# A change to a kernel

A Trainium2 kernel in Tile. Each change is traced through the code before it is run; then its result is given, and at the end why.

## The inputs

From the reference program:

~~~python
kernel_name = 'mk_xattn_ffn_d1_seqx_r4_2eec75'
~~~

The reference program's inputs, by name, type and shape:

~~~text
x: float32 [32, 128, 512]
ctx_2048: float32 [32, 128, 512]
L0_xattn_Wq: float32 [128, 128]
L0_xattn_bq: float32 [128]
L0_xattn_Wk: float32 [128, 128]
L0_xattn_bk: float32 [128]
L0_xattn_Wv: float32 [128, 128]
L0_xattn_bv: float32 [128]
L0_xattn_Wo: float32 [128, 128]
L0_xattn_bo: float32 [128]
L0_ffn_w_gate: float32 [2048, 512]
L0_ffn_w_up: float32 [2048, 512]
L0_ffn_w_down: float32 [512, 2048]
~~~

## The kernel

This version passes the check below. Parts that the changes do not touch are left out, as marked.

~~~python
import heapq
from contextlib import ExitStack
import numpy as np
import concourse.bass as bass
import concourse.tile as tile
from concourse import mybir
from concourse._compat import with_exitstack
F32 = mybir.dt.float32
FR = mybir.dt.float32r
BF = mybir.dt.bfloat16
F8 = mybir.dt.float8e4
AF = mybir.ActivationFunctionType
ALU = mybir.AluOpType
AX = mybir.AxisListType
PSUM = bass.MemoryType.PSUM
DRAM = bass.MemoryType.DRAM
MAGIC = 12582912.0
EPS = 1e-5
CFG = {
    "a": 17509.3,
    "a2": 9932.1,
    "a3": 18519.2,
# ... lines 23 to 56 left out
RINGS = {
    "xt": 2, "ct": 2, "cv": 2, "ln": 1, "R": 1, "RR": 1, "X": 1, "va": 3, "xd": 3, "qk": 4,
    "pS": 1, "pT": 1, "P": 5, "pa": 1, "U": 2, "N": 1, "xr": 1, "RB": 1, "x1": 4, "l2": 1,
    "xq": 1, "xqT": 2, "pf": 3, "z0": 2, "z1": 1, "hl": 2, "y": 1, "yq": 2, "ot": 1,
}
class Plan:
    LAT = {"pe": 0.2, "act": 0.2, "dve": 0.15, "pool": 0.15, "sp": 0.0}
    TABLE = 1.28
    DMA = (0.45, 0.65, 1.3)
    TURN = 0.1
    COLD = 0.1
    MODE = {"full": 0, "fast": 0, "half": 1, "cols": 2}
    def __init__(self, nc, rings, cfg):
        self.nc = nc
        self.free = dict.fromkeys(("pe", "act", "dve", "pool", "sp", "dma"), 0.0)
        self.port = {"dve": 0.0, "pool": 0.0}
        self.slots = {k: [0.0] * n for k, n in rings.items()}
        self.marks = {}
        self.tasks = []
        self.cfg = cfg
        self.now = 0.0
        self.done = 0.0
        self.eng = None
        self.table = None
        self.mode = 0
        self.locked = False
        self.tail = 0
    def put(self, ring, n=1):
        for _ in range(n):
            heapq.heappush(self.slots[ring], self.now)
    def mark(self, *key):
        self.marks[key] = self.now
    def add(self, name, gen):
        self.tasks.append([self.cfg[name], 0.0, None, gen, name, 0.0, None, 0.0])
    def step(self, t):
        self.now = max(t[1], t[7] + self.LAT[t[6]]) if t[6] else t[1]
# ... lines 93 to 123 left out
    def start(self, t, e):
        r = t[2]
        s = max(t[1], self.free[e])
        if t[6]:
            s = max(s, t[7] + (self.LAT[t[6]] if t[6] != e else 0.0))
        k = r[2] if len(r) > 2 else None
        if e == "pe":
            turn = self.MODE[k or "full"] != self.mode
            if turn:
                s = max(s, self.free[e] + self.TURN)
            if k in ("half", "fast") and (turn or s > self.free[e] + 0.1):
                s += self.COLD
        elif e == "pool":
            s = max(s, self.port["dve"])
        elif k == "port":
            s = max(s, self.port["pool"])
        return s
    def run(self):
        for t in list(self.tasks):
# ... lines 143 to 195 left out
):
    nc = tc.nc
    NB, C, T = x.shape
    NI = wgt.shape[1] // 128
    const = ctx.enter_context(tc.tile_pool(name="const", bufs=1))
    wts = ctx.enter_context(tc.tile_pool(name="wts", bufs=1))
    xp = ctx.enter_context(tc.tile_pool(name="xp", bufs=2))
    rp = ctx.enter_context(tc.tile_pool(name="rp", bufs=1))
    sp = ctx.enter_context(tc.tile_pool(name="sp", bufs=1))
    pp = ctx.enter_context(tc.tile_pool(name="pp", bufs=RINGS["P"]))
    op = ctx.enter_context(tc.tile_pool(name="op", bufs=1))
    sm = ctx.enter_context(tc.tile_pool(name="sm", bufs=2))
    fp = ctx.enter_context(tc.tile_pool(name="fp", bufs=1))
    ch = ctx.enter_context(tc.tile_pool(name="ch", bufs=2))
    x1p = ctx.enter_context(tc.tile_pool(name="x1p", bufs=RINGS["x1"]))
    dr = ctx.enter_context(tc.tile_pool(name="dr", bufs=3, space=DRAM))
    ps_s = ctx.enter_context(tc.tile_pool(name="ps_s", bufs=1, space=PSUM))
    ps_t = ctx.enter_context(tc.tile_pool(name="ps_t", bufs=1, space=PSUM))
    ps_a = ctx.enter_context(tc.tile_pool(name="ps_a", bufs=1, space=PSUM))
    ps_f = ctx.enter_context(tc.tile_pool(name="ps_f", bufs=3, space=PSUM))
    MHALF = const.tile([128, 1], F32, name="MHALF")
    nc.vector.memset(MHALF, -0.5)
    ones = const.tile([128, 128], F32, name="ones")
    nc.vector.memset(ones, 1.0)
    MAG = const.tile([128, 1], F32, name="MAG")
    nc.vector.memset(MAG, MAGIC)
    NMAG = const.tile([128, 1], F32, name="NMAG")
    nc.vector.memset(NMAG, -MAGIC)
    zeros = const.tile([128, 1], F32, name="zeros")
    nc.vector.memset(zeros, 0.0)
    vas = []
    for i in range(3):
        va = const.tile([128, 4, 8, 32], F32, name=f"va{i}")
        nc.gpsimd.memset(va[:, :, :, 16:32], 1.0)
        vas.append(va)
    qss = [sp.tile([128, 2, T], FR, name=f"qs{i}") for i in range(4)]
    kss = [sp.tile([128, 2, T], FR, name=f"ks{i}") for i in range(4)]
    CW = const.tile([128, 387], F32, name="CW")
    WQ, WK, WVT, BRP, MASK = CW[:, 0:128], CW[:, 128:256], CW[:, 256:384], CW[:, 384:386], CW[:, 386:387]
    CM = const.tile([128, 386], F32, name="CM")
    EYE, WOT, HADF, BVO = CM[:, 0:128], CM[:, 128:256], CM[:, 256:384], CM[:, 384:386]
    ROPE = const.tile([128, 2, T], F32, name="ROPE")
    COS, SIN = ROPE[:, 0, :], ROPE[:, 1, :]
    HAD = const.tile([128, 128], FR, name="HAD")
    BO = const.tile([128, 1], F32, name="BO")
    E = {"pe": nc.tensor, "act": nc.scalar, "dve": nc.vector, "pool": nc.gpsimd}
    WGQ = wts.tile([128, 4, NI * 128], F8, name="WGQ")
    WUQ = wts.tile([128, 4, NI * 128], F8, name="WUQ")
    WDQ = wts.tile([128, NI, 512], F8, name="WDQ")
    SW = const.tile([128, 3], F32, name="SW")
    p = Plan(nc, RINGS, CFG)
    p.tail = NB - 2
    st = [dict() for _ in range(NB)]
    NU = 2 * NB
    def s_const():
        for t, src, k in ((CW, cw, "cw"), (ROPE, rope, "rope"), (CM, cm, "cm")):
            yield "dma", 1.4 if k == "rope" else 0.6
            nc.sync.dma_start(out=t, in_=src)
            p.marks[(k,)] = p.done
        yield "on", "cm"
        yield "act", 0.2
# ... lines 257 to 260 left out
        pb = ps_f.tile([128, 512], F32, name="pf")
        nc.tensor.matmul(pb[:, 0:1], WOT, BVO[:, 0:1], start=True, stop=True)
        yield "dve", 0.1
        nc.vector.tensor_tensor(BO, pb[:, 0:1], BVO[:, 1:2], ALU.add)
        p.put("pf")
        p.mark("bo")
    def s_init():
        yield "on", "cw"
        z = zeros[:, :, None].to_broadcast([128, 2, T])
        for i in range(4):
            yield ("dve", "pool"), (1.13, 1.4), "port"
            E[p.eng].tensor_scalar(kss[i], z, MASK, None, ALU.add)
            p.mark("ks", i)
    SC = const.tile([128, 3], F32, name="SC")
    acc = const.tile([128, 12], F32, name="acc")
    srcs = [
        (wgt.rearrange("(k p) i -> k p i", p=128), WGQ),
        (wut.rearrange("(k p) i -> k p i", p=128), WUQ),
        (wdt.rearrange("(k j p) i -> k p j i", p=128, j=4), WDQ.rearrange("p (k j) i -> p k (j i)", k=4)),
    ]
    WT = {}
    WR = ("z0", "z1", "z0", "y")
    def s_w():
        for n in range(24):
            m, k = divmod(n % 12, 4)
            src = srcs[m][0][k]
            yield "get", WR[n % 4]
            yield "dma", 2.9
            w = fp.tile([128, 2048], F32, name=WR[n % 4], bufs=2 if WR[n % 4] == "z0" else 1)
            nc.sync.dma_start(out=w.rearrange("p (j i) -> p j i", j=4) if m == 2 else w, in_=src)
            WT[n] = w
            p.marks["w", n] = p.done
            p.now = p.done - 2.9
    def s_w1():
# ... lines 295 to 305 left out
        pw = ps_f.tile([128, 512], F32, name="pf")
# ... lines 307 to 315 left out
    def s_w2():
        yield "on", "sw"
        for n in range(12, 24):
            m, k = divmod(n % 12, 4)
            yield "on", "w", n
            yield ("pool", "dve"), (2.7, 1.25)
            w = WT[n]
            E[p.eng].tensor_scalar(w, w, SC[:, m : m + 1], MAGIC, ALU.mult, ALU.add)
            p.mark("w2", n)
    def s_w3():
        for n in range(12, 24):
            yield "on", "w2", n
            yield "dve", 1.2
            w = WT[n]
            nc.vector.tensor_scalar(w, w, MAGIC - 1.0, MAGIC + 1.0, ALU.max, ALU.min)
            p.mark("w3", n)
    def s_w4():
        for n in range(12, 24):
            m, k = divmod(n % 12, 4)
            yield "on", "w3", n
            yield "act", 1.95
            nc.scalar.activation(srcs[m][1][:, k, :], WT.pop(n), AF.Identity, bias=NMAG, saturate=False)
            p.put(WR[n % 4])
            if k == 3:
                p.mark("wr", m)
    def ln_stats(src, g):
        yield "dve", 0.6
        bs = sm.tile([128, 6], F32, name=g + "bs")
        nc.vector.bn_stats(bs, src)
        yield "dve", 0.08
        mv = sm.tile([128, 2], F32, name=g + "mv")
        nc.vector.bn_aggr(mv, bs)
        yield "dve", 0.14
        r = sm.tile([128, 1], F32, name=g + "rstd")
        nc.vector.tensor_scalar(r, mv[:, 1:2], EPS, None, ALU.add)
        yield "pool", 0.52
        r2 = sm.tile([128, 1], F32, name=g + "rstd2")
        nc.gpsimd.tensor_tensor(r2, r, MHALF, ALU.pow)
        yield "dve", 0.2
        nm = sm.tile([128, 1], F32, name=g + "nm")
        nc.vector.tensor_scalar(nm, mv[:, 0:1], r2, -1.0, ALU.mult, ALU.mult)
        return nm, r2
    def s_load():
        for b in range(NB):
# ... lines 360 to 365 left out
            s["x"] = xp.tile([128, T], F32, name="xt")
            nc.sync.dma_start(out=s["x"], in_=x[b])
            yield "dma", 0.73
            s["c"] = xp.tile([128, T], F32, name="ct")
            nc.sync.dma_start(out=s["c"], in_=cx[b])
            p.marks["ld", b] = p.done
    def proj(ps, r, ct, ln):
        for dh in range(2):
            w = bass.ds(64 * r + 32 * dh, 32)
            nc.tensor.matmul(ps[64 * dh + 32 : 64 * dh + 64, :], WK[:, w], ct, start=True, stop=True)
            nc.tensor.matmul(ps[64 * dh : 64 * dh + 32, :], WQ[:, w], ln, start=True, stop=True)
    def s_a():
        for b in range(NB):
# ... lines 379 to 384 left out
            yield "act", 0.59
            ln = xp.tile([128, T], F32, name="ln", bufs=1)
            nc.scalar.activation(ln, xt, AF.Identity, bias=nm, scale=r)
            p.put("xt")
            s["ln"] = ln
            p.mark("ln", b)
    def s_a2():
        for b in range(NB):
# ... lines 393 to 398 left out
            yield "get", "pf"
            yield "pe", 0.98, "cols"
            pr = ps_f.tile([128, 512], F32, name="pf")
            proj(pr, 0, ct, ln)
            yield "get", "R"
            yield "act", 0.585
            R = rp.tile([128, T], F32, name="R")
            nc.scalar.activation(R, pr, AF.Identity, bias=BRP[:, 0:1])
            p.put("pf")
            yield "get", "RR"
            yield "dma", 0.4, 0.56
            RR = rp.tile([128, T], F32, name="RR")
            nc.sync.dma_start(out=RR[0:64, :], in_=R[64:128, :])
            yield "dma", 0.4, 0.56
            nc.sync.dma_start(out=RR[64:128, :], in_=R[0:64, :])
            p.marks["rr", b] = p.done
            yield "get", "pf"
            yield "pe", 0.98, "cols"
            pq = ps_f.tile([128, 512], F32, name="pf")
            proj(pq, 1, ct, ln)
            p.put("ln")
            p.put("ct")
            yield "get", "X"
            yield "act", 0.585
            X = rp.tile([128, 4, T], FR, name="X")
            nc.scalar.activation(X[:, 1, :], pq, AF.Identity, bias=BRP[:, 1:2])
            yield "dve", 0.66
            nc.vector.scalar_tensor_tensor(
                X[:, 3, :], pq, BRP[:, 1:2], X[:, 1, :].bitcast(F32), ALU.add, ALU.subtract
            )
            p.put("pf")
# ... lines 430 to 432 left out
            xd = s["xd"] = dr.tile([8, 128, T], FR, name="xd")
# ... lines 434 to 439 left out
    def s_v():
        for b in range(NB):
# ... lines 442 to 446 left out
            yield "get", "pf"
            yield "pe", 0.94
            pv = ps_f.tile([128, 512], F32, name="pf")
            for kt in range(4):
                nc.tensor.matmul(
                    pv[:, bass.ts(kt, 128)], ct[:, bass.ts(kt, 128)], WVT, start=True, stop=True
                )
            p.put("cv")
            yield "get", "va"
            yield "act", 0.48
            nc.scalar.copy(
                vas[b % 3].rearrange("p k h d -> p (k h) d")[:, :, 0:16],
                pv.rearrange("p (kh d) -> p kh d", d=16),
            )
            p.put("pf")
            p.mark("va", b)
    def s_a3():
        for b in range(NB):
# ... lines 465 to 467 left out
            R, RR, X = s["R"]
# ... lines 469 to 515 left out
    SQ = {}
    def s_mpe():
        for u in range(NU):
# ... lines 519 to 521 left out
            for n in range(8):
# ... lines 523 to 526 left out
                ps = ps_s.tile([128, 2, 512], F32, name="pS")
# ... lines 528 to 532 left out
    def s_mdve():
        for u in range(NU):
            M = sm.tile([128, 16], F32, name="M")
# ... lines 536 to 545 left out
    def s_mfin():
        for u in range(NU):
# ... lines 548 to 552 left out
            M = SQ.pop(u)
# ... lines 554 to 556 left out
            pm = ps_f.tile([128, 512], F32, name="pf")
            nc.tensor.transpose(pm[0:16, 0:128], M, EYE)
            yield "act", 0.2
            mT = sm.tile([16, 2, 128], FR, name="mT")
# ... lines 561 to 565 left out
            md = dr.tile([2, 4, 512], FR, name="md")
# ... lines 567 to 574 left out
    TQ = {}
    def s_epe():
        for u in range(NU):
# ... lines 578 to 580 left out
            for n in range(8):
# ... lines 582 to 585 left out
                ps = ps_t.tile([128, 2, 512], F32, name="pT")
# ... lines 587 to 592 left out
    def s_eact():
        for u in range(NU):
            for n in range(8):
                yield "at", 0.5 * u + n / 16
                yield "get", "P"
                yield "on", "t", u, n
                yield "act", 0.86, "exp"
                P = pp.tile([128, 2, T], F32, name="P")
                nc.scalar.activation(P, TQ[u, n], AF.Exp, scale=0.25)
                TQ[u, n] = P
                p.put("pT")
                p.mark("p", u, n)
    def s_eav():
        for u in range(NU):
            b, hf = divmod(u, 2)
            va = vas[b % 3]
            yield "on", "va", b
            yield "get", "pa"
            for kt in range(4):
                yield "at", 0.5 * u + kt / 8
                yield "on", "p", u, 2 * kt + 1
                yield "pe", 0.98, "cols"
                if kt == 0:
                    av = ps_a.tile([128, 512], F32, name="pav")
                for t in range(2):
                    P = TQ.pop((u, 2 * kt + t))
                    for e in range(2):
                        h = 2 * t + e
                        nc.tensor.matmul(
                            av[32 * h : 32 * h + 32, :],
                            va[:, kt, 4 * hf + h, :],
                            P[:, e],
                            start=(kt == 0),
                            stop=(kt == 3),
                        )
                p.put("P", 2)
            if hf:
                p.put("va")
            TQ[u] = av
            p.mark("av", u)
    def s_u():
        for u in range(NU):
# ... lines 635 to 639 left out
            if hf == 0:
                st[b]["ud"] = dr.tile([2, 128, T], F32, name="ud")
            U = op.tile([128, T], F32, name="U", bufs=2)
# ... lines 643 to 649 left out
    def s_o():
        for b in range(NB):
# ... lines 652 to 657 left out
            sc = sm.tile([128, 32], F32, name="sc")
# ... lines 659 to 662 left out
            N = op.tile([128, T], F32, name="N")
# ... lines 664 to 666 left out
            xr = op.tile([128, T], F32, name="xr")
# ... lines 668 to 671 left out
            rc = sm.tile([128, 32], F32, name="rc")
            nc.vector.reciprocal(rc, sc)
            yield "dma", 0.1
            rd = dr.tile([8, T], F32, name="rd")
# ... lines 676 to 679 left out
            RB = op.tile([128, T], F32, name="RB")
# ... lines 681 to 692 left out
            po = ps_f.tile([128, 512], F32, name="pf")
# ... lines 694 to 696 left out
            x1 = x1p.tile([128, T], F32, name="x1")
# ... lines 698 to 702 left out
    def s_o2():
        for b in range(NB):
# ... lines 705 to 708 left out
            nm, r = yield from ln_stats(x1, "o")
            yield "get", "l2"
            yield "act", 0.59
            l2 = xp.tile([128, T], F32, name="l2", bufs=1)
            nc.scalar.activation(l2, x1, AF.Identity, bias=nm, scale=r)
            yield "dve", 0.6
            ax = sm.tile([128, 1], F32, name="ax")
            nc.vector.tensor_reduce(ax, l2, AX.X, ALU.max, apply_absolute_value=True)
            yield "dve", 0.08
            nc.vector.tensor_scalar(ax, ax, EPS, 1.0 / 128.0, ALU.max, ALU.mult)
            yield "dve", 0.08
            sx = sm.tile([128, 1], F32, name="sx")
            nc.vector.reciprocal(sx, ax)
            yield "get", "xq"
            yield "dve", 0.35, "port"
            nc.vector.tensor_scalar(l2, l2, sx, MAGIC, ALU.mult, ALU.add)
            yield "dve", 0.34, "port"
            xq = xp.tile([128, T], BF, name="xq", bufs=1)
            nc.vector.tensor_scalar(xq, l2, -MAGIC, 127.0, ALU.add, ALU.min)
            p.put("l2")
            yield "get", "xqT"
            yield "dma", 0.5, 1.23
            xqT = fp.tile([128, 4, 128], BF, name="xqT", bufs=2)
            s["xqT"] = xqT
            nc.sync.dma_start_transpose(out=xqT, in_=xq)
            p.now = p.done
            p.put("xq")
            if b == 0:
                yield "on", "sw"
            yield "dve", 0.2
            tk = sm.tile([128, 1], F32, name="tk", bufs=4)
            nc.vector.tensor_scalar(tk, ax, SW[:, 0:1], None, ALU.mult)
            cu = sm.tile([128, 1], F32, name="cu", bufs=4)
            s["tk"], s["cu"] = tk, cu
            nc.vector.tensor_scalar(cu, ax, SW[:, 1:2], (1.0 / np.sqrt(NI * 128)).item(), ALU.mult, ALU.mult)
            p.mark("o", b)
    def ffn_mm(ps, xqT, W, c):
        for k in range(4):
            nc.tensor.matmul(ps, xqT[:, k, :], W[:, k, bass.ts(c, 512)], start=(k == 0), stop=(k == 3))
    F = {}
    def s_gpe():
        for b in range(NB):
            s = st[b]
            yield "at", b
            yield "on", "o", b
            if b == 0:
                yield "on", "wr", 0
            yield "get", "z0"
            for c in range(4):
                yield "get", "pf"
                yield "pe", 0.864
                F["g", b, c] = ps_f.tile([128, 512], F32, name="pf")
                ffn_mm(F["g", b, c], s["xqT"], WGQ, c)
                p.mark("g", b, c)
            p.mark("gm", b)
    def s_gact():
        for b in range(NB):
            s = st[b]
            yield "at", b
            yield "on", "g", b, 1
            for c in range(4):
                yield "on", "g", b, c
                yield "act", 0.585, "silu", c < 3
                if c == 0:
                    s["z"] = fp.tile([128, 2048], F32, name="z0", bufs=2)
                nc.scalar.activation(s["z"][:, bass.ts(c, 512)], F.pop(("g", b, c)), AF.Silu, scale=s["tk"])
                p.put("pf")
                p.mark("gate", b, c)
    def s_upe():
        for b in range(NB):
            s = st[b]
            yield "at", b
            yield "on", "gm", b
            if b == 0:
                yield "on", "wr", 1
            for c in (0, 2, 1, 3):
                yield "get", "pf"
                yield "pe", 0.864
                F["u", b, c] = ps_f.tile([128, 512], F32, name="pf")
                ffn_mm(F["u", b, c], s["xqT"], WUQ, c)
                p.mark("u", b, c)
            p.put("xqT")
    def s_udve():
        for b in range(NB):
            yield "at", b
            for c in (0, 2, 1, 3):
                yield "on", "gate", b, c
                yield "on", "u", b, c
                yield "dve", 0.602
                zc = st[b]["z"][:, bass.ts(c, 512)]
                nc.vector.tensor_tensor(zc, zc, F.pop(("u", b, c)), ALU.mult)
                p.put("pf")
                p.mark("up", b, c)
    def s_bf(hf):
        for b in range(NB):
            yield "at", b
            yield "on", "up", b, 2
            if hf == 0:
                yield "get", "z1"
                st[b]["z1"] = fp.tile([128, 2048], F32, name="z1")
                p.mark("z1", b)
            else:
                yield "on", "z1", b
            src, dst = st[b]["z"], st[b]["z1"]
            yield "on", "up", b, hf
            yield "on", "up", b, hf + 2
            for i, w in enumerate((1024, 512, 256, 128)):
                n = 1024 // w
                a = src.rearrange("p (n x w) -> p n x w", x=2, w=w)
                d = dst.rearrange("p (n x w) -> p n x w", x=2, w=w)
                if n == 1:
                    u = (slice(None), 0, slice(None), slice(512 * hf, 512 * hf + 512))
                else:
                    u = (slice(None), slice(n // 2 * hf, n // 2 * hf + n // 2), slice(None), slice(None))
                av, dv = a[u], d[u]
                ix = lambda v, k: v[:, k] if n == 1 else v[:, :, k]
                for k, o in enumerate((ALU.add, ALU.subtract)):
                    yield ("pool", "dve"), (1.24, 0.602), "port"
                    E[p.eng].tensor_tensor(ix(dv, k), ix(av, 0), ix(av, 1), o)
                if i == 0:
                    p.mark("b0", b, hf)
                    yield "on", "b0", b, 1 - hf
                src, dst = dst, src
            p.mark("bf", b, hf)
            if hf:
                yield "on", "bf", b, 0
                p.put("z1")
    def s_zt():
        for b in range(NB):
            yield "at", b
            for c in range(4):
                yield "on", "bf", b, c // 2
                yield "get", "hl"
                yield "get", "pf"
                yield "pe", 0.44
                ps = ps_f.tile([128, 4, 128], F32, name="pf")
                for i in range(4):
                    nc.tensor.transpose(ps[:, i, :], st[b]["z"][:, bass.ts(4 * c + i, 128)], EYE)
                F["z", b, c] = ps
                p.mark("zt", b, c)
            p.put("z0")
    def s_hi():
        for b in range(NB):
            yield "at", b
            for c in range(4):
                yield "on", "zt", b, c
                yield "act", 0.48
                t = ch.tile([128, 4, 128], FR, name="hi")
                nc.scalar.copy(t, F["z", b, c])
                F["hi", b, c] = t
                p.mark("hi", b, c)
    def s_lo():
        for b in range(NB):
            yield "at", b
            for c in range(4):
                yield "on", "hi", b, c
                yield "dve", 0.602
                t = ch.tile([128, 4, 128], FR, name="lo")
                nc.vector.tensor_tensor(t, F.pop(("z", b, c)), F["hi", b, c].bitcast(F32), ALU.subtract)
                F["lo", b, c] = t
                p.put("pf")
                p.mark("lo", b, c)
    def s_hm():
        for b in range(NB):
            yield "at", b
            for c in range(4):
                yield "on", "lo", b, c
                if c == 0:
                    yield "get", "y"
                yield "get", "pf"
                yield "pe", 0.47, "fast"
                ps = ps_f.tile([128, 4, 128], F32, name="pf")
                h, t = F.pop(("hi", b, c)), F.pop(("lo", b, c))
                nc.tensor.matmul(ps, HAD, h, start=True, stop=False)
                nc.tensor.matmul(ps, HAD, t, start=False, stop=True)
                F["y", b, c] = ps
                p.put("hl")
                p.mark("hm", b, c)
    def s_yv():
        for b in range(NB):
            yield "at", b
            for c in range(4):
                yield "on", "hm", b, c
                yield "act", 0.48
                if c == 0:
                    st[b]["y"] = fp.tile([128, NI, 128], F32, name="y")
                y = st[b]["y"]
                nc.scalar.copy(y[:, 4 * c : 4 * c + 4], F.pop(("y", b, c)))
                p.put("pf")
                p.mark("yv", b, c)
    def s_am():
        for b in range(NB):
            s = st[b]
            yield "at", b
            for h in range(2):
                yield "on", "yv", b, 2 * h + 1
                yield "dve", 1.88
                if h == 0:
                    ya = sm.tile([128, 2, 128], F32, name="ya", bufs=1)
                nc.vector.tensor_reduce(
                    ya[:, h],
                    s["y"][:, 8 * h : 8 * h + 8].rearrange("p j t -> p t j"),
                    AX.X,
                    ALU.max,
                    apply_absolute_value=True,
                )
            yield "get", "pf"
            yield "pe", 0.12
            ps = ps_f.tile([128, 512], F32, name="pf")
            for h in range(2):
                nc.tensor.transpose(ps[:, bass.ts(h, 128)], ya[:, h], EYE)
            yield "dve", 0.33
            yc = sm.tile([128, 1], F32, name="yc", bufs=3)
            yr = sm.tile([128, 1], F32, name="yr", bufs=3)
            nc.vector.tensor_reduce(yc, ps[:, 0:256], AX.X, ALU.max)
            p.put("pf")
            yield "dve", 0.08
            nc.vector.tensor_scalar(yc, yc, s["cu"], EPS, ALU.mult, ALU.max)
            yield "dve", 0.08
            nc.vector.tensor_scalar(yc, yc, 1.0 / 128.0, None, ALU.mult)
            yield "dve", 0.08
            nc.vector.reciprocal(yr, yc)
            yield "dve", 0.08
            nc.vector.tensor_scalar(yr, yr, s["cu"], None, ALU.mult)
            yield "act", 0.27
            yb = sm.tile([128, 128], F32, name="yb", bufs=1)
            nc.scalar.activation(yb, ones, AF.Identity, scale=yr)
            yield "get", "pf"
            yield "pe", 0.06
            pb = ps_f.tile([128, 512], F32, name="pf")
            nc.tensor.transpose(pb[:, 0:128], yb, EYE)
            yield "act", 0.16
            YB = sm.tile([128, 1, 128], F32, name="YB", bufs=1)
            nc.scalar.copy(YB[:, 0], pb[:, 0:128])
            p.put("pf")
            s["yc"], s["YB"] = yc, YB
            p.mark("had", b)
            yield "dve", 0.08
            nc.vector.tensor_scalar(yc, yc, SW[:, 2:3], None, ALU.mult)
    def s_q():
        for b in range(NB):
            yield "at", b
            yield "on", "had", b
            for hf in range(2):
                yield ("pool", "dve"), (2.33, 1.14), "port"
                y = st[b]["y"][:, 8 * hf : 8 * hf + 8]
                E[p.eng].tensor_tensor(y, y, st[b]["YB"].to_broadcast([128, 8, 128]), ALU.mult)
                p.mark("q", b, hf)
    def s_q1():
        for b in range(NB):
            yield "at", b
            for hf in range(2):
                yield "on", "q", b, hf
                yield "act", 1.05
                y = st[b]["y"][:, 8 * hf : 8 * hf + 8]
                nc.scalar.activation(y, y, AF.Identity, bias=MAG)
                p.mark("q1", b, hf)
    def s_q2():
        for b in range(NB):
            s = st[b]
            yield "at", b
            yield "get", "yq"
            for hf in range(2):
                yield "on", "q1", b, hf
                yield "dve", 0.6, "port"
                if hf == 0:
                    s["yq"] = fp.tile([128, NI, 128], BF, name="yq", bufs=RINGS["yq"])
                w = slice(8 * hf, 8 * hf + 8)
                nc.vector.tensor_scalar(s["yq"][:, w], s["y"][:, w], -MAGIC, 127.0, ALU.add, ALU.min)
                p.mark("yq", b, hf)
            p.put("y")
    def s_dn():
        for b in range(NB):
            s = st[b]
            yield "at", b
            yield "on", "yq", b, 0
            if b == 0:
                yield "on", "wr", 2
            yield "get", "pf"
            ps = ps_f.tile([128, 512], F32, name="pf")
            for g in range(4):
                if g == 2:
                    yield "on", "yq", b, 1
                yield "pe", 0.864
                for j in range(4 * g, 4 * g + 4):
                    nc.tensor.matmul(ps, s["yq"][:, j, :], WDQ[:, j, :], start=(j == 0), stop=(j == NI - 1))
            p.put("yq")
            yield "get", "ot"
            yield "dve", 0.66
            ot = op.tile([128, T], F32, name="ot")
            nc.vector.scalar_tensor_tensor(ot, ps, s["yc"], s["x1"], ALU.mult, ALU.add)
            p.put("pf")
            p.put("x1")
            yield "dma", 0.73
            nc.sync.dma_start(out=out[b], in_=ot)
            p.now = p.done
            p.put("ot")
# ... lines 1006 to 1016 left out
_INS = ["x", "cx", "cw", "cm", "wgt", "wut", "wdt", "rope"]
def _layout(i):
    f = np.float32
    a = {k: np.asarray(v) for k, v in i.items()}
    T = a["x"].shape[2]
    def rows(w, d0):
        w = w.reshape(2, 4, 16, -1)[:, :, d0 : d0 + 8].reshape(2, 4, 2, 4, -1)
        return w.transpose(2, 0, 3, 1, 4).reshape(64, -1)
    r = {"x": a["x"], "cx": a["ctx_2048"]}
    wq, wk = (np.concatenate([rows(a["L0_xattn_W" + n], d) for d in (0, 8)]).T for n in "qk")
    bq, bk = a["L0_xattn_bq"], a["L0_xattn_bk"]
    b = [np.stack([rows(z, d).reshape(2, 32) for z in (bq, bk)], 1).reshape(128) for d in (0, 8)]
    mask = np.zeros((128, 1), f)
    mask[[48, 49, 112, 113]] = -1.0
    r["cw"] = np.concatenate([wq, wk, a["L0_xattn_Wv"].T, np.stack(b, 1), mask], 1)
    h = np.ones((1, 1), f)
    while h.shape[0] < 128:
        h = np.block([[h, h], [h, -h]])
    bvo = np.stack([a["L0_xattn_bv"], a["L0_xattn_bo"]], 1)
    r["cm"] = np.concatenate([np.eye(128, dtype=f), a["L0_xattn_Wo"].T, h, bvo], 1)
    r["wgt"] = a["L0_ffn_w_gate"].T
    r["wut"] = a["L0_ffn_w_up"].T
# ... lines 1039 to 1042 left out
    c8 = np.tile(np.repeat(co, 4, 0), (2, 1))
    s8 = np.tile(np.repeat(si, 4, 0), (2, 1))
    r["rope"] = np.stack([np.tile(c8, (4, 1)), np.concatenate([-s8, -s8, s8, s8], 0)], 1)
    return {k: np.ascontiguousarray(r[k], dtype=f) for k in _INS}
def kernel(**inputs):
    import concourse.bacc as _bacc
    import concourse.tile as _tile
    from concourse.bass_utils import run_bass_kernel_spmd as _run
    arrays = _layout(inputs)
    nc = _bacc.Bacc("TRN2", target_bir_lowering=False, num_devices=1)
    args = [nc.dram_tensor(k, v.shape, F32, kind="ExternalInput").ap() for k, v in arrays.items()]
    args.append(nc.dram_tensor("out", arrays["x"].shape, F32, kind="ExternalOutput").ap())
    with _tile.TileContext(nc) as tc:
        xattn_ffn(tc, *args)
    r = _run(nc, [arrays], core_ids=[0])
    return r.results[0]["out"]
~~~

## The check

Each version is built for the chip and then run in the instruction-level simulator with its race detector on. The run must end, and the outputs must be finite and agree with the reference within bounds. A version can fail by a data race, a semaphore race, a deadlock, NaN or inf, wrong values, a read of memory that it has not written, or a refusal by the build. The simulator fills memory that was never written with NaN and refuses most reads of bytes that still belong to an earlier tile. Tile gives a tile its slot at its first write; tiles of one tag take their slots in the order in which the code first writes them, while other ready work may be reordered; a deadlock over slots is found when the kernel is built.

## Change 1, to the kernel above

~~~diff
--- before.py
+++ after.py
@@ -57,12 +57,12 @@
 RINGS = {
     "xt": 2, "ct": 2, "cv": 2, "ln": 1, "R": 1, "RR": 1, "X": 1, "va": 3, "xd": 3, "qk": 4,
     "pS": 1, "pT": 1, "P": 5, "pa": 1, "U": 2, "N": 1, "xr": 1, "RB": 1, "x1": 4, "l2": 1,
-    "xq": 1, "xqT": 2, "pf": 3, "z0": 2, "z1": 1, "hl": 2, "y": 1, "yq": 2, "ot": 1,
+    "xq": 1, "xqT": 2, "pf": 1, "pg": 1, "z0": 2, "z1": 1, "hl": 1, "y": 1, "yq": 2, "ot": 1,
 }
 class Plan:
-    LAT = {"pe": 0.2, "act": 0.2, "dve": 0.15, "pool": 0.15, "sp": 0.0}
-    TABLE = 1.28
-    DMA = (0.45, 0.65, 1.3)
+    LAT = {"pe": 0.22, "act": 0.16, "dve": 0.15, "pool": 0.15, "sp": 0.0}
+    TABLE = 1.41
+    DMA = (0.45, 0.65, 2.0)
     TURN = 0.1
     COLD = 0.1
     MODE = {"full": 0, "fast": 0, "half": 1, "cols": 2}
@@ -129,10 +129,8 @@
         k = r[2] if len(r) > 2 else None
         if e == "pe":
             turn = self.MODE[k or "full"] != self.mode
-            if turn:
-                s = max(s, self.free[e] + self.TURN)
-            if k in ("half", "fast") and (turn or s > self.free[e] + 0.1):
-                s += self.COLD
+            cold = self.COLD if k in ("half", "fast") else 0.0
+            s = max(s + cold, self.free[e] + (self.TURN + cold if turn else 0.0))
         elif e == "pool":
             s = max(s, self.port["dve"])
         elif k == "port":
@@ -206,13 +204,14 @@
     op = ctx.enter_context(tc.tile_pool(name="op", bufs=1))
     sm = ctx.enter_context(tc.tile_pool(name="sm", bufs=2))
     fp = ctx.enter_context(tc.tile_pool(name="fp", bufs=1))
-    ch = ctx.enter_context(tc.tile_pool(name="ch", bufs=2))
+    ch = ctx.enter_context(tc.tile_pool(name="ch", bufs=RINGS["hl"]))
     x1p = ctx.enter_context(tc.tile_pool(name="x1p", bufs=RINGS["x1"]))
     dr = ctx.enter_context(tc.tile_pool(name="dr", bufs=3, space=DRAM))
     ps_s = ctx.enter_context(tc.tile_pool(name="ps_s", bufs=1, space=PSUM))
     ps_t = ctx.enter_context(tc.tile_pool(name="ps_t", bufs=1, space=PSUM))
     ps_a = ctx.enter_context(tc.tile_pool(name="ps_a", bufs=1, space=PSUM))
-    ps_f = ctx.enter_context(tc.tile_pool(name="ps_f", bufs=3, space=PSUM))
+    ps_g = ctx.enter_context(tc.tile_pool(name="ps_g", bufs=1, space=PSUM))
+    ps_f = ctx.enter_context(tc.tile_pool(name="ps_f", bufs=1, space=PSUM))
     MHALF = const.tile([128, 1], F32, name="MHALF")
     nc.vector.memset(MHALF, -0.5)
     ones = const.tile([128, 128], F32, name="ones")
@@ -221,17 +220,20 @@
     nc.vector.memset(MAG, MAGIC)
     NMAG = const.tile([128, 1], F32, name="NMAG")
     nc.vector.memset(NMAG, -MAGIC)
+    MAG7 = const.tile([128, 1], F32, name="MAG7")
+    nc.vector.memset(MAG7, MAGIC + 127.0)
     zeros = const.tile([128, 1], F32, name="zeros")
     nc.vector.memset(zeros, 0.0)
     vas = []
-    for i in range(3):
+    for i in range(RINGS["va"]):
         va = const.tile([128, 4, 8, 32], F32, name=f"va{i}")
         nc.gpsimd.memset(va[:, :, :, 16:32], 1.0)
         vas.append(va)
     qss = [sp.tile([128, 2, T], FR, name=f"qs{i}") for i in range(4)]
     kss = [sp.tile([128, 2, T], FR, name=f"ks{i}") for i in range(4)]
-    CW = const.tile([128, 387], F32, name="CW")
+    CW = const.tile([128, 388], F32, name="CW")
     WQ, WK, WVT, BRP, MASK = CW[:, 0:128], CW[:, 128:256], CW[:, 256:384], CW[:, 384:386], CW[:, 386:387]
+    NEGC = CW[:, 387:388]
     CM = const.tile([128, 386], F32, name="CM")
     EYE, WOT, HADF, BVO = CM[:, 0:128], CM[:, 128:256], CM[:, 256:384], CM[:, 384:386]
     ROPE = const.tile([128, 2, T], F32, name="ROPE")
@@ -243,6 +245,10 @@
     WUQ = wts.tile([128, 4, NI * 128], F8, name="WUQ")
     WDQ = wts.tile([128, NI, 512], F8, name="WDQ")
     SW = const.tile([128, 3], F32, name="SW")
+    ob = const.tile([128, 1], BF, name="ob")
+    nc.vector.memset(ob, 1.0)
+    NEG = const.tile([2, 128], BF, name="NEG")
+    CS = const.tile([2, 512], BF, name="CS")
     p = Plan(nc, RINGS, CFG)
     p.tail = NB - 2
     st = [dict() for _ in range(NB)]
@@ -266,6 +272,8 @@
         p.mark("bo")
     def s_init():
         yield "on", "cw"
+        yield "dve", 0.2
+        nc.vector.tensor_scalar(NEG, ones[0:2, :], NEGC[0:2], None, ALU.mult)
         z = zeros[:, :, None].to_broadcast([128, 2, T])
         for i in range(4):
             yield ("dve", "pool"), (1.13, 1.4), "port"
@@ -336,8 +344,30 @@
             yield "act", 1.95
             nc.scalar.activation(srcs[m][1][:, k, :], WT.pop(n), AF.Identity, bias=NMAG, saturate=False)
             p.put(WR[n % 4])
-            if k == 3:
+            if k == 3 and m < 2:
                 p.mark("wr", m)
+        yield "get", "y"
+        yield "get", "pf"
+        yield "pe", 3.5
+        pc = ps_f.tile([128, 512], F32, name="pf")
+        for j in range(NI):
+            nc.tensor.matmul(pc[0:1, :], ob, WDQ[:, j, :], start=(j == 0), stop=(j == NI - 1))
+        yield "dve", 0.6
+        w = fp.tile([128, 2048], F32, name="y")
+        ca, cb = w[0:1, 0:512], w[0:1, 512:1024].bitcast(BF).rearrange("p (a f) -> p a f", a=2)
+        nc.vector.tensor_scalar(ca, pc[0:1, :], 1.0 / 64.0, MAGIC, ALU.mult, ALU.add)
+        yield "dve", 0.6, "port"
+        nc.vector.tensor_scalar(cb[:, 0], ca, -MAGIC, None, ALU.add)
+        yield "dve", 0.6, "port"
+        nc.vector.tensor_scalar(ca, ca, -MAGIC, -64.0, ALU.add, ALU.mult)
+        yield "dve", 0.6
+        nc.vector.tensor_tensor(cb[:, 1], pc[0:1, :], ca, ALU.add)
+        p.put("pf")
+        yield "dma", 0.1
+        nc.sync.dma_start(out=CS, in_=cb)
+        p.now = p.done
+        p.put("y")
+        p.mark("wr", 2)
     def ln_stats(src, g):
         yield "dve", 0.6
         bs = sm.tile([128, 6], F32, name=g + "bs")
@@ -382,7 +412,7 @@
             xt = s["x"]
             nm, r = yield from ln_stats(xt, "a")
             yield "get", "ln"
-            yield "act", 0.59
+            yield "act", 0.78
             ln = xp.tile([128, T], F32, name="ln", bufs=1)
             nc.scalar.activation(ln, xt, AF.Identity, bias=nm, scale=r)
             p.put("xt")
@@ -396,11 +426,11 @@
             ct, ln = s["c"], s["ln"]
             if b == 0:
                 yield "on", "cw"
+            yield "get", "R"
             yield "get", "pf"
             yield "pe", 0.98, "cols"
             pr = ps_f.tile([128, 512], F32, name="pf")
             proj(pr, 0, ct, ln)
-            yield "get", "R"
             yield "act", 0.585
             R = rp.tile([128, T], F32, name="R")
             nc.scalar.activation(R, pr, AF.Identity, bias=BRP[:, 0:1])
@@ -412,13 +442,13 @@
             yield "dma", 0.4, 0.56
             nc.sync.dma_start(out=RR[64:128, :], in_=R[0:64, :])
             p.marks["rr", b] = p.done
+            yield "get", "X"
             yield "get", "pf"
             yield "pe", 0.98, "cols"
             pq = ps_f.tile([128, 512], F32, name="pf")
             proj(pq, 1, ct, ln)
             p.put("ln")
             p.put("ct")
-            yield "get", "X"
             yield "act", 0.585
             X = rp.tile([128, 4, T], FR, name="X")
             nc.scalar.activation(X[:, 1, :], pq, AF.Identity, bias=BRP[:, 1:2])
@@ -444,6 +474,7 @@
             ct = st[b]["c"]
             if b == 0:
                 yield "on", "cw"
+            yield "get", "va"
             yield "get", "pf"
             yield "pe", 0.94
             pv = ps_f.tile([128, 512], F32, name="pf")
@@ -452,10 +483,9 @@
                     pv[:, bass.ts(kt, 128)], ct[:, bass.ts(kt, 128)], WVT, start=True, stop=True
                 )
             p.put("cv")
-            yield "get", "va"
             yield "act", 0.48
             nc.scalar.copy(
-                vas[b % 3].rearrange("p k h d -> p (k h) d")[:, :, 0:16],
+                vas[b % RINGS["va"]].rearrange("p k h d -> p (k h) d")[:, :, 0:16],
                 pv.rearrange("p (kh d) -> p kh d", d=16),
             )
             p.put("pf")
@@ -596,7 +626,7 @@
                 yield "at", 0.5 * u + n / 16
                 yield "get", "P"
                 yield "on", "t", u, n
-                yield "act", 0.86, "exp"
+                yield "act", 0.92, "exp"
                 P = pp.tile([128, 2, T], F32, name="P")
                 nc.scalar.activation(P, TQ[u, n], AF.Exp, scale=0.25)
                 TQ[u, n] = P
@@ -605,7 +635,7 @@
     def s_eav():
         for u in range(NU):
             b, hf = divmod(u, 2)
-            va = vas[b % 3]
+            va = vas[b % RINGS["va"]]
             yield "on", "va", b
             yield "get", "pa"
             for kt in range(4):
@@ -708,7 +738,7 @@
             x1 = s["x1"]
             nm, r = yield from ln_stats(x1, "o")
             yield "get", "l2"
-            yield "act", 0.59
+            yield "act", 0.75
             l2 = xp.tile([128, T], F32, name="l2", bufs=1)
             nc.scalar.activation(l2, x1, AF.Identity, bias=nm, scale=r)
             yield "dve", 0.6
@@ -720,11 +750,14 @@
             sx = sm.tile([128, 1], F32, name="sx")
             nc.vector.reciprocal(sx, ax)
             yield "get", "xq"
-            yield "dve", 0.35, "port"
-            nc.vector.tensor_scalar(l2, l2, sx, MAGIC, ALU.mult, ALU.add)
-            yield "dve", 0.34, "port"
+            yield "get", "pf"
+            yield "act", 0.75
+            w = ps_f.tile([128, 512], F32, name="pf")
+            nc.scalar.activation(w, l2, AF.Identity, bias=MAG, scale=sx)
+            yield "dve", 0.6
             xq = xp.tile([128, T], BF, name="xq", bufs=1)
-            nc.vector.tensor_scalar(xq, l2, -MAGIC, 127.0, ALU.add, ALU.min)
+            nc.vector.tensor_scalar(xq, w, -MAGIC, 127.0, ALU.add, ALU.min)
+            p.put("pf")
             p.put("l2")
             yield "get", "xqT"
             yield "dma", 0.5, 1.23
@@ -735,17 +768,23 @@
             p.put("xq")
             if b == 0:
                 yield "on", "sw"
-            yield "dve", 0.2
+            yield "dve", 0.14
             tk = sm.tile([128, 1], F32, name="tk", bufs=4)
             nc.vector.tensor_scalar(tk, ax, SW[:, 0:1], None, ALU.mult)
+            yield "dve", 0.14
             cu = sm.tile([128, 1], F32, name="cu", bufs=4)
             s["tk"], s["cu"] = tk, cu
             nc.vector.tensor_scalar(cu, ax, SW[:, 1:2], (1.0 / np.sqrt(NI * 128)).item(), ALU.mult, ALU.mult)
             p.mark("o", b)
-    def ffn_mm(ps, xqT, W, c):
-        for k in range(4):
-            nc.tensor.matmul(ps, xqT[:, k, :], W[:, k, bass.ts(c, 512)], start=(k == 0), stop=(k == 3))
+    def ffn_mm(ps, xqT, W, hf):
+        for j in range(2):
+            for k in range(4):
+                nc.tensor.matmul(
+                    ps[:, j], xqT[:, k, :], W[:, k, bass.ts(hf + 2 * j, 512)], start=(k == 0), stop=(k == 3)
+                )
     F = {}
+    def zpair(z, hf):
+        return z.rearrange("p (j h c) -> p h j c", j=2, h=2)[:, hf]
     def s_gpe():
         for b in range(NB):
             s = st[b]
@@ -754,26 +793,25 @@
             if b == 0:
                 yield "on", "wr", 0
             yield "get", "z0"
-            for c in range(4):
-                yield "get", "pf"
-                yield "pe", 0.864
-                F["g", b, c] = ps_f.tile([128, 512], F32, name="pf")
-                ffn_mm(F["g", b, c], s["xqT"], WGQ, c)
-                p.mark("g", b, c)
+            for hf in range(2):
+                yield "get", "pg"
+                yield "pe", 1.73
+                F["g", b, hf] = ps_g.tile([128, 2, 512], F32, name="pg")
+                ffn_mm(F["g", b, hf], s["xqT"], WGQ, hf)
+                p.mark("g", b, hf)
             p.mark("gm", b)
     def s_gact():
         for b in range(NB):
             s = st[b]
             yield "at", b
-            yield "on", "g", b, 1
-            for c in range(4):
-                yield "on", "g", b, c
-                yield "act", 0.585, "silu", c < 3
-                if c == 0:
+            for hf in range(2):
+                yield "on", "g", b, hf
+                yield "act", 0.96, "silu", hf == 0
+                if hf == 0:
                     s["z"] = fp.tile([128, 2048], F32, name="z0", bufs=2)
-                nc.scalar.activation(s["z"][:, bass.ts(c, 512)], F.pop(("g", b, c)), AF.Silu, scale=s["tk"])
-                p.put("pf")
-                p.mark("gate", b, c)
+                nc.scalar.activation(zpair(s["z"], hf), F.pop(("g", b, hf)), AF.Silu, scale=s["tk"])
+                p.put("pg")
+                p.mark("gate", b, hf)
     def s_upe():
         for b in range(NB):
             s = st[b]
@@ -781,28 +819,28 @@
             yield "on", "gm", b
             if b == 0:
                 yield "on", "wr", 1
-            for c in (0, 2, 1, 3):
-                yield "get", "pf"
-                yield "pe", 0.864
-                F["u", b, c] = ps_f.tile([128, 512], F32, name="pf")
-                ffn_mm(F["u", b, c], s["xqT"], WUQ, c)
-                p.mark("u", b, c)
+            for hf in range(2):
+                yield "get", "pg"
+                yield "pe", 1.73
+                F["u", b, hf] = ps_g.tile([128, 2, 512], F32, name="pg")
+                ffn_mm(F["u", b, hf], s["xqT"], WUQ, hf)
+                p.mark("u", b, hf)
             p.put("xqT")
     def s_udve():
         for b in range(NB):
             yield "at", b
-            for c in (0, 2, 1, 3):
-                yield "on", "gate", b, c
-                yield "on", "u", b, c
-                yield "dve", 0.602
-                zc = st[b]["z"][:, bass.ts(c, 512)]
-                nc.vector.tensor_tensor(zc, zc, F.pop(("u", b, c)), ALU.mult)
-                p.put("pf")
-                p.mark("up", b, c)
+            for hf in range(2):
+                yield "on", "gate", b, hf
+                yield "on", "u", b, hf
+                yield "dve", 1.13
+                zc = zpair(st[b]["z"], hf)
+                nc.vector.tensor_tensor(zc, zc, F.pop(("u", b, hf)), ALU.mult)
+                p.put("pg")
+                p.mark("up", b, hf)
     def s_bf(hf):
         for b in range(NB):
             yield "at", b
-            yield "on", "up", b, 2
+            yield "on", "up", b, 0
             if hf == 0:
                 yield "get", "z1"
                 st[b]["z1"] = fp.tile([128, 2048], F32, name="z1")
@@ -811,7 +849,6 @@
                 yield "on", "z1", b
             src, dst = st[b]["z"], st[b]["z1"]
             yield "on", "up", b, hf
-            yield "on", "up", b, hf + 2
             for i, w in enumerate((1024, 512, 256, 128)):
                 n = 1024 // w
                 a = src.rearrange("p (n x w) -> p n x w", x=2, w=w)
@@ -836,72 +873,74 @@
     def s_zt():
         for b in range(NB):
             yield "at", b
-            for c in range(4):
-                yield "on", "bf", b, c // 2
+            for c in range(2):
+                yield "on", "bf", b, c
                 yield "get", "hl"
-                yield "get", "pf"
-                yield "pe", 0.44
-                ps = ps_f.tile([128, 4, 128], F32, name="pf")
-                for i in range(4):
-                    nc.tensor.transpose(ps[:, i, :], st[b]["z"][:, bass.ts(4 * c + i, 128)], EYE)
+                yield "get", "pg"
+                yield "pe", 0.9
+                ps = ps_g.tile([128, 8, 128], F32, name="pg")
+                for i in range(8):
+                    nc.tensor.transpose(ps[:, i, :], st[b]["z"][:, bass.ts(8 * c + i, 128)], EYE)
                 F["z", b, c] = ps
                 p.mark("zt", b, c)
             p.put("z0")
     def s_hi():
         for b in range(NB):
             yield "at", b
-            for c in range(4):
+            for c in range(2):
                 yield "on", "zt", b, c
-                yield "act", 0.48
-                t = ch.tile([128, 4, 128], FR, name="hi")
+                yield "act", 0.86
+                t = ch.tile([128, 8, 128], FR, name="hi")
                 nc.scalar.copy(t, F["z", b, c])
                 F["hi", b, c] = t
                 p.mark("hi", b, c)
     def s_lo():
         for b in range(NB):
             yield "at", b
-            for c in range(4):
+            for c in range(2):
                 yield "on", "hi", b, c
-                yield "dve", 0.602
-                t = ch.tile([128, 4, 128], FR, name="lo")
+                yield "dve", 1.13
+                t = ch.tile([128, 8, 128], FR, name="lo")
                 nc.vector.tensor_tensor(t, F.pop(("z", b, c)), F["hi", b, c].bitcast(F32), ALU.subtract)
                 F["lo", b, c] = t
-                p.put("pf")
+                p.put("pg")
                 p.mark("lo", b, c)
     def s_hm():
         for b in range(NB):
             yield "at", b
-            for c in range(4):
+            for c in range(2):
                 yield "on", "lo", b, c
                 if c == 0:
                     yield "get", "y"
-                yield "get", "pf"
-                yield "pe", 0.47, "fast"
-                ps = ps_f.tile([128, 4, 128], F32, name="pf")
-                h, t = F.pop(("hi", b, c)), F.pop(("lo", b, c))
-                nc.tensor.matmul(ps, HAD, h, start=True, stop=False)
-                nc.tensor.matmul(ps, HAD, t, start=False, stop=True)
+                yield "get", "pg"
+                yield "pe", 0.94, "fast"
+                ps = ps_g.tile([128, 8, 128], F32, name="pg")
+                v = F.pop(("hi", b, c)), F.pop(("lo", b, c))
+                for j in range(2):
+                    w = slice(4 * j, 4 * j + 4)
+                    for k in range(2):
+                        nc.tensor.matmul(ps[:, w], HAD, v[k][:, w], start=(k == 0), stop=(k == 1))
                 F["y", b, c] = ps
                 p.put("hl")
                 p.mark("hm", b, c)
     def s_yv():
         for b in range(NB):
             yield "at", b
-            for c in range(4):
+            for c in range(2):
                 yield "on", "hm", b, c
-                yield "act", 0.48
+                yield "act", 0.86
                 if c == 0:
                     st[b]["y"] = fp.tile([128, NI, 128], F32, name="y")
                 y = st[b]["y"]
-                nc.scalar.copy(y[:, 4 * c : 4 * c + 4], F.pop(("y", b, c)))
-                p.put("pf")
+                nc.scalar.copy(y[:, 8 * c : 8 * c + 8], F.pop(("y", b, c)))
+                p.put("pg")
                 p.mark("yv", b, c)
     def s_am():
         for b in range(NB):
             s = st[b]
             yield "at", b
             for h in range(2):
-                yield "on", "yv", b, 2 * h + 1
+                yield "on", "yv", b, h
                 yield "dve", 1.88
                 if h == 0:
                     ya = sm.tile([128, 2, 128], F32, name="ya", bufs=1)
@@ -944,7 +983,7 @@
             s["yc"], s["YB"] = yc, YB
             p.mark("had", b)
             yield "dve", 0.08
-            nc.vector.tensor_scalar(yc, yc, SW[:, 2:3], None, ALU.mult)
+            nc.vector.tensor_scalar(yc, yc, SW[:, 2:3], -1.0, ALU.mult, ALU.mult)
     def s_q():
         for b in range(NB):
             yield "at", b
@@ -970,11 +1009,11 @@
             yield "get", "yq"
             for hf in range(2):
                 yield "on", "q1", b, hf
-                yield "dve", 0.6, "port"
+                yield "act", 1.05
                 if hf == 0:
                     s["yq"] = fp.tile([128, NI, 128], BF, name="yq", bufs=RINGS["yq"])
                 w = slice(8 * hf, 8 * hf + 8)
-                nc.vector.tensor_scalar(s["yq"][:, w], s["y"][:, w], -MAGIC, 127.0, ALU.add, ALU.min)
+                nc.scalar.activation(s["yq"][:, w], s["y"][:, w], AF.Relu, bias=MAG7, scale=-1.0)
                 p.mark("yq", b, hf)
             p.put("y")
     def s_dn():
@@ -986,12 +1025,13 @@
                 yield "on", "wr", 2
             yield "get", "pf"
             ps = ps_f.tile([128, 512], F32, name="pf")
-            for g in range(4):
-                if g == 2:
+            for g in range(2):
+                if g:
                     yield "on", "yq", b, 1
-                yield "pe", 0.864
-                for j in range(4 * g, 4 * g + 4):
-                    nc.tensor.matmul(ps, s["yq"][:, j, :], WDQ[:, j, :], start=(j == 0), stop=(j == NI - 1))
+                yield "pe", 1.73 + 0.22 * g
+                for j in range(8 * g, 8 * g + 8):
+                    nc.tensor.matmul(ps, s["yq"][:, j, :], WDQ[:, j, :], start=(j == 0), stop=False)
+            nc.tensor.matmul(ps, NEG, CS, start=False, stop=True)
             p.put("yq")
             yield "get", "ot"
             yield "dve", 0.66
@@ -1026,8 +1066,9 @@
     wq, wk = (np.concatenate([rows(a["L0_xattn_W" + n], d) for d in (0, 8)]).T for n in "qk")
     bq, bk = a["L0_xattn_bq"], a["L0_xattn_bk"]
     b = [np.stack([rows(z, d).reshape(2, 32) for z in (bq, bk)], 1).reshape(128) for d in (0, 8)]
-    mask = np.zeros((128, 1), f)
-    mask[[48, 49, 112, 113]] = -1.0
+    mask = np.zeros((128, 2), f)
+    mask[[48, 49, 112, 113], 0] = -1.0
+    mask[0:2, 1] = -127.0 * 64.0, -127.0
     r["cw"] = np.concatenate([wq, wk, a["L0_xattn_Wv"].T, np.stack(b, 1), mask], 1)
     h = np.ones((1, 1), f)
     while h.shape[0] < 128:
~~~

### Trace

1. Hunks in order.
- RINGS, `LAT`, `TABLE`, `DMA`, `start`: planner numbers; `pf` 3→1, new `pg` 1, `hl` 2→1.
- Pools: `ch` bufs 1, new PSUM `ps_g` bufs 1, `ps_f` bufs 1.
- Constants: `MAG7`, `CW` 388 columns with `NEGC`, `ob`, `NEG` [2,128] BF, `CS` [2,512] BF.
- `s_init`: writes `NEG`.
- `s_w4`: column sums of `WDQ` into `pc` (tag pf), split into `cb` (tag y), DMA to `CS`; mark `wr,2` moves.
- `s_a`, `s_a2`, `s_v`, `s_eact`, `s_eav`: costs, gets of R, X, va moved before pf, `RINGS["va"]` = 3.
- `s_o2`: rounding through a PSUM tile `w` by ScalarE.
- `ffn_mm`, `zpair`, gate/up stages: two halves in [128,2,512] `pg` tiles.
- `s_bf`: waits changed. `s_zt` to `s_am`: 2 chunks of 8.
- `yc` negated; `s_q2` becomes a Relu; `s_dn` adds `NEG`·`CS`.
- `_layout`: mask gets a second column.

2. PSUM banks: pS 2, pT 2, pav 1, pg 2 (1024 fp32 = 4 KiB), pf 1: 8 of 8. Each matmul output (`ps[:, j]`, `ps[:, w]` = 4×128, `pc[0:1, :]`) is 512 fp32, one bank. Groups in one bank are closed before the next opens: j=0 runs k=0..3 in bank 0, then j=1 in bank 1. SBUF: `hi`+`lo` were 2×2×2 KiB and are 2×1×4 KiB, the same 8 KiB; new constants add about 1.3 KiB. The total is not summed here.

3. Does one pf slot deadlock? A holder of pf that waits on a ring or mark is the risk. `s_a2`, `s_v`, `s_o2` take R, X, va, xq first. `s_dn` holds pf across `yield "on", "yq", b, 1`; `s_q`, `s_q1`, `s_q2` need only `had` b, marked after `s_am` put pf, and the yq slot, already taken before `yq,b,0`. Then `get "ot"`: put by the previous trip after its DMA. `s_w4` takes y, then pf; y is free since `p.put(WR[23 % 4])`, or held by `s_hm` b=0 until `s_q2` puts it, which needs pf only from `s_am`, and `s_w4` does not hold pf while waiting for y. The pf holders in s_const, s_w1, s_mfin and s_o are partly left out and cannot be traced.

4. Does one pg slot deadlock? Gate hf is freed by `s_gact`, which at hf=0 writes z0, taken before `get "pg"`. `s_upe` starts after `gm`, and takes pg only after `s_gact` put half 1, so both `gate` marks exist for `s_udve`. `s_zt` takes hl, then pg; `s_lo` puts pg; `s_hm` takes y (c=0), then pg, puts hl. While b+1 waits for y, b needs neither hl nor pg any more. `s_gpe` b+2 waits for z0 holding nothing; `s_zt` puts it after c=1. No cycle appears.

5. Indices. `zpair`: column = j·1024 + h·512 + c, so hf=0 covers chunks 0, 2 and hf=1 chunks 1, 3; `bass.ts(hf + 2 * j, 512)` gives the same. `s_bf` stage 0 reads columns 512·hf and 1024+512·hf, exactly pair hf, guarded by `"up", b, hf`. The removed `hf + 2` wait is contained in it. Stage 1 writes z half hf only after `"b0", b, 1 - hf`. `s_zt` c reads blocks 8c..8c+7, columns 0–1023 or 1024–2047, the half finished at `bf,b,c`. `s_yv` writes `y[:, 8c:8c+8]`, read by `s_am` h=c.

6. Arithmetic of the new quantiser. y holds MAGIC+q after `s_q1`. Relu(−(MAGIC+q)+MAGIC+127) = max(127−q, 0) = 127 − min(q,127), from 0 to 255, exact in bf16. The sum is 127·S − Σ q·W with S the column sum. `NEG` rows are −8128 and −127, both 7 significant bits. a = round(S/64), |a| ≤ 32; `ca` becomes −64a; `cb[:,1]` = S − 64a, |·| ≤ 32. The correction is −8128a − 127(S−64a) = −127·S. PSUM holds −Σ q·W, integers under 2^24, and `yc` carries −1.0 after `yr` was formed. The result is equal to the old one. `NEG` is written in `s_init` after `cw`, long before `s_dn`.

7. `s_o2`: ScalarE writes fp32 to PSUM, legal; VectorE reads one PSUM input. The Trainium skill (ScalarE: Activation LUTs) states scale and bias are one fused multiply-add with a single rounding, so only ties differ from the two-step form. Every later pf group opens with `start=True`, so stale bits play no part.

8. The DMA `nc.sync.dma_start(out=CS, in_=cb)`. `w[0:1, 512:1024]` is 2048 bytes, 1024 bf16, shape [1,1024]. `rearrange("p (a f) -> p a f", a=2)` gives [1,2,512], partition in dim 0. Both halves are written, by `tensor_scalar(cb[:, 0], ...)` and `tensor_tensor(cb[:, 1], ...)`, before the read. `CS` is [2,512] on partitions 0–1. Element counts agree at 1024, the ranks differ (3 against 2). The source is a contiguous run inside one partition, and no later dim steps partitions, so the warning in the Trainium skill (DMA: Bandwidth & Descriptors) on partition steps in non-leading dims is not met. In element order row 0 is a and row 1 the remainder, matching `NEG`. Whether the builder accepts differing ranks, the Trainium skill does not say; this stays open.

9. Remaining operands. `matmul(pc[0:1, :], ob, WDQ[:, j, :])`: stationary [128,1] bf16, moving fp8, the dtype pair of the down projection; output 1 partition from partition 0. `matmul(ps, NEG, CS, start=False, stop=True)`: K=2, both at partition 0, output all 128 partitions of the bank that j=15 just wrote. This is a smaller row tile after full-array matmuls into one bank. The Trainium skill (PSUM — Partial Sum Buffer) warns that different row tiles of one tiling mode collide on a bank. Here the tile starts at row 0, which the preceding full matmul occupies too, so these are not two disjoint tiles running side by side. `s_dn` b=0 waits `"wr", 2`, marked after the `CS` DMA; `WDQ` k=0..3 is written at n=20..23 before the sums. `tensor_scalar(NEG, ones[0:2, :], NEGC[0:2], ...)` starts all operands at partition 0. In-place `ca` overlaps exactly, not partially.

10. Weighing. No certain fault was found: banks fill exactly 8, the slot chains close, the algebra returns the old value. Open risks: a build refusal of the rank-mismatched `CS` DMA, a planner deadlock on the single pf slot in unprinted holders, the K=2 matmul flagged as a bank conflict. The riskiest new access is the read of `CS` in `s_dn`, closed by `p.mark("wr", 2)` after its DMA and `yield "on", "wr", 2`. The version is expected to pass.

Verdict before the run: it passes the check (chance of passing: 66 in 100).

### Result

The version passed the check.

## Why change 1 passed

A near version failed with a data race:

~~~text
PsumBankConflict: PSUM bank conflict (core 0): PE WRITE(pg_1394) and the earlier PE WRITE(pg_1394) both use PSUM bank 5, partitions 0-31, and nothing orders them: the earlier instruction is PE instruction #448 and engine PE is only synchronized with PE instructions through #425. PSUM collision: two Tensor Engine matmuls from different row tiles (stationary operands at SBUF partitions 0 and 64, tiling mode 64x128) write the same PSUM bank quadrant (partitions 0-127 and 0-127) without ordering. The PE array runs different row tiles of one tiling mode concurrently; on trn2 this is NRT error 1004 (PSUM_COLLISION) at 4 or more fp32 columns per matmul and silently wrong sums at 1-2 columns.
[cut]
~~~

From that version to this one (the hunks that bear on the fault; 8 others are left out):

~~~diff
--- before.py
+++ after.py
@@ -633,5 +636,5 @@
         for u in range(NU):
             b, hf = divmod(u, 2)
-            va = vas[b % 3]
+            va = vas[b % RINGS["va"]]
             yield "on", "va", b
             yield "get", "pa"
@@ -826,5 +822,5 @@
             for hf in range(2):
                 yield "get", "pg"
-                yield "pe", 1.73, "half"
+                yield "pe", 1.73
                 F["u", b, hf] = ps_g.tile([128, 2, 512], F32, name="pg")
                 ffn_mm(F["u", b, hf], s["xqT"], WUQ, hf)
@@ -882,12 +878,8 @@
                 yield "get", "hl"
                 yield "get", "pg"
-                yield "pe", 0.88, "half"
+                yield "pe", 0.9
                 ps = ps_g.tile([128, 8, 128], F32, name="pg")
-                for r in range(2):
-                    for i in range(4):
-                        for j in range(2):
-                            h = HALF[j ^ r]
-                            k = 4 * j + i
-                            nc.tensor.transpose(ps[:, k, h], st[b]["z"][h, bass.ts(8 * c + k, 128)], EYE[h, h])
+                for i in range(8):
+                    nc.tensor.transpose(ps[:, i, :], st[b]["z"][:, bass.ts(8 * c + i, 128)], EYE)
                 F["z", b, c] = ps
                 p.mark("zt", b, c)
~~~

The weakest place was the new two-bank `pg` tile, where TensorE writes several groups with only queue order between them. The passing `ffn_mm` keeps every matmul full-array: `xqT[:, k, :]` and `W[:, k, ...]` span all 128 partitions, and each `ps[:, j]` is one bank holding one group, opened by `start=(k == 0)`.

In `s_zt` the near version sliced the operands with `h = HALF[j ^ r]`. Bank j was written by the 64-row tile `HALF[j]` at r=0 and by the other tile at r=1, on the same output partitions. The message names this: "stationary operands at SBUF partitions 0 and 64, tiling mode 64x128", both writing `pg_1394`, bank 5. The rule comes from the Trainium skill ("PSUM — Partial Sum Buffer"), and the message agrees with it: different row tiles of one tiling mode may not write one bank at once, and software must synchronise them.

Of the printed lines only `s_zt` uses `HALF`; `s_upe` shows just the planner mode `"half"`. The transposes of `s_zt` fit the message: 64 rows, 128 columns, outputs on partitions 0-127 of one bank. The message does not name the stage, and the near version's `ffn_mm` is not printed, so a pair there cannot be ruled out. The passing version drops `HALF` in `s_zt`, and its `ffn_mm` has none.

`matmul(ps, NEG, CS, start=False, stop=True)` has no second tile at another row offset in its bank. The simulator accepted it; on the chip this is not run.

The trace in hindsight. The forecast held for sound reasons. Step 9 applied the deciding rule, on row tiles sharing a bank, but only to the `NEG`, `CS` matmul; step 2 checked `pg` groups per bank without stating that the operands are full-array. Step 3 rested on left-out pf holders in s_const, s_w1, s_mfin and s_o. Step 8 rested on unknown builder behaviour, and step 2 did not form the SBUF total. The pass settles the build doubts: the [1,2,512] to [2,512] DMA was accepted, one pf slot did not deadlock, and space sufficed. For the K=2 matmul it shows only that the simulator raised no conflict.

To carry over. When a change regroups matmuls into a shared PSUM tile, list for each bank the SBUF start partition and row count of every stationary operand. Two row tiles of one tiling mode writing the same bank and quadrant are not kept apart by TensorE queue order.
